# A change to a kernel

A Trainium2 kernel in Tile. Each change is traced through the code before it is run; then its result is given, and at the end why.

## The kernel

This version passes the check below. Parts that the changes do not touch are left out, as marked.

~~~python
from contextlib import ExitStack, nullcontext
import concourse.bass as bass
import concourse.tile as tile
from concourse import mybir
from concourse.masks import make_identity
from concourse._compat import with_exitstack
F32 = mybir.dt.float32
BF16 = mybir.dt.bfloat16
F32R = mybir.dt.float32r
AF = mybir.ActivationFunctionType
ALU = mybir.AluOpType
AX = mybir.AxisListType
P = 128
N_HEADS = 32
GROUP = 64
LN_EPS = 1e-5
RMS_EPS = 2.0**-23
MASKED = -3.0e38
@with_exitstack
def macaron_block(
    ctx: ExitStack,
    tc: tile.TileContext,
    x: bass.AP,
    wq_t: bass.AP,
    wk_t: bass.AP,
    wv_t: bass.AP,
    wo_t: bass.AP,
    w_gate_up: bass.AP,
    w_proj: bass.AP,
    out: bass.AP,
):
    nc = tc.nc
    B, T, D = x.shape
    FF = w_proj.shape[1]
    TB, DC, FC = T // P, D // P, FF // P
    DK = D // N_HEADS
    NG = P // 32
    const = ctx.enter_context(tc.tile_pool(name="const", bufs=1))
    small = ctx.enter_context(tc.tile_pool(name="small", bufs=4))
    dram = ctx.enter_context(tc.tile_pool(name="dram", bufs=1, space=bass.MemoryType.DRAM))
    ident = const.tile([P, P], F32, name="ident")
    make_identity(nc, ident)
    ident16 = const.tile([P, P], BF16, name="ident16")
    nc.vector.tensor_copy(ident16, ident)
    ones = const.tile([P, 1], F32, name="ones")
    nc.vector.memset(ones, 1.0)
    mhalf = const.tile([P, TB], F32, name="mhalf")
    nc.vector.memset(mhalf, -0.5)
    scale = 1.0 / float(DK) ** 0.5
    by_group = ident.rearrange("p (g r) -> p g r", r=32)
    half0 = const.tile([P, 1], F32, name="half0")
    half1 = const.tile([P, 1], F32, name="half1")
    at16 = const.tile([P, 1], F32, name="at16")
    at0 = const.tile([P, 1], F32, name="at0")
    nc.vector.tensor_reduce(half0, by_group[:, :, :DK], AX.XY, ALU.add)
    nc.vector.tensor_reduce(half1, by_group[:, :, DK:], AX.XY, ALU.add)
    nc.vector.tensor_reduce(at16, by_group[:, :, DK : DK + 1], AX.XY, ALU.add)
    nc.vector.tensor_reduce(at0, by_group[:, :, 0:1], AX.XY, ALU.add)
    scale0 = const.tile([P, 1], F32, name="scale0")
    scale1 = const.tile([P, 1], F32, name="scale1")
    nc.vector.tensor_scalar(scale0, half0, scale, None, ALU.mult)
    nc.vector.tensor_scalar(scale1, half1, scale, None, ALU.mult)
    window = const.tile([P, 2 * P], F32, name="window")
    nc.gpsimd.memset(window, 0.0)
    nc.gpsimd.affine_select(
        out=window, in_=window, compare_op=ALU.is_ge, fill=MASKED,
        base=P, pattern=[[-1, 2 * P]], channel_multiplier=1,
    )
    nc.gpsimd.affine_select(
        out=window, in_=window, compare_op=ALU.is_ge, fill=MASKED,
        base=0, pattern=[[1, 2 * P]], channel_multiplier=-1,
    )
# ... lines 73 to 78 stand in the diff
        return stack.enter_context(
            tc.tile_pool(name=name, bufs=bufs, space=space, reuse_waits="tile")
# ... lines 81 to 130 stand in the diff
        if split:
            xs = xspool.tile([P, 2, DC, T], F32R, tag="xs", name=f"xs_{name}")
        else:
            xs = xspool.tile([P, DC, T], F32, tag="xs", name=f"xs_{name}")
        mv = small.tile([P, TB, 2], F32, tag="mv", name=f"mv_{name}")
        rstd = small.tile([P, TB], F32, tag="nrstd", name=f"rstd_{name}")
        def statistics(t):
            st = small.tile([P, 6], F32, tag="st", name=f"st_{name}_{t}")
            nc.vector.bn_stats(st, xt[:, t, :])
            nc.vector.bn_aggr(mv[:, t, :], st)
            if t == TB - 1:
                var = small.tile([P, TB], F32, tag="nvar", name=f"var_{name}")
                nc.vector.tensor_scalar(var, mv[:, :, 1], LN_EPS, None, ALU.add)
                inv_sqrt(rstd, var)
        xns = {}
        def scaled(t):
            xns[t] = xnpool.tile([P, D], F32, tag="xn", name=f"xn_{name}_{t}")
            nc.vector.tensor_scalar(
                xns[t], xt[:, t, :], mv[:, t, 0:1], rstd[:, t : t + 1], ALU.subtract, ALU.mult
            )
        def transposed(t):
            xn = xns.pop(t)
            pt = psum.tile([P, DC, P], F32, tag=tag, name=f"ptn_{name}_{t}")
            for c in range(DC):
                nc.tensor.transpose(pt[:, c, :], xn[:, c * P : (c + 1) * P], ident)
            cols = slice(t * P, (t + 1) * P)
            if split:
                nc.scalar.copy(xs[:, 0, :, cols], pt)
                nc.vector.tensor_tensor(
                    xs[:, 1, :, cols], pt, xs[:, 0, :, cols].bitcast(F32), ALU.subtract
                )
            else:
# ... lines 163 to 306 stand in the diff
        xspool = pool(s, "xs_b", 2)
        xnpool = pool(s, "xn_b", 2)
        fixed = {
            name: pool(s, f"{name}_b", 1)
            for name in ("wv", "wq", "wk", "vones0", "negs", "wo", "vones1")
        }
        ring = pool(s, "ring_b", 4)
        probs = pool(s, "probs_b", 3)
        opool = pool(s, "o_b", 8)
        work = pool(s, "work_b", 3)
        ps_s = pool(s, "ps_s", 6, PSUM)
        ps_av = pool(s, "ps_av", 1, PSUM)
        ps_mm = pool(s, "ps_mm_b", 1, PSUM)
        xss, norms = {}, {}
        def row_loaded(b):
            xt = xpool.tile([P, TB, D], F32, tag="x", name=f"x_b{b}")
            nc.sync.dma_start(xt, rows_a[b])
            xss[b], *norms[b] = norm(xnpool, xspool, ps_s, "s", xt, False, f"b{b}")
        row_loaded(0)
        attn_w = {}
        for name, src in (("wv", wv_t), ("wq", wq_t), ("wk", wk_t), ("wo", wo_t)):
            attn_w[name] = fixed[name].tile([P, DC, D], F32, name=f"{name}_sb")
            nc.sync.dma_start(attn_w[name], src.rearrange("(c p) e -> p c e", p=P))
        vones = [
            fixed[f"vones{i}"].tile([P, TB, N_HEADS, 2 * DK], F32, name=f"vones{i}_sb")
            for i in range(2)
        ]
        negs = [fixed["negs"].tile([P, TB, P], F32, name=f"negs{i}") for i in range(2)]
        for tile_ in vones:
            nc.gpsimd.memset(tile_[:, :, :, DK:], 1.0)
        for tile_ in negs:
            nc.gpsimd.memset(tile_, 0.0)
        later, xrs = [], {}
        abTs, qs, ks, kz, pTs, avs, abs_, os_, oTs = {}, {}, {}, {}, {}, {}, {}, {}, {}
        NJ = DC
        units = B * NJ * TB
        def of(u):
            return u // TB // NJ, u // TB % NJ, u % TB
        def sum_of_products(name, pairs, done):
            space, tag = (ps_mm, "mm") if 0 <= u < units else (ps_s, "s")
            ps = space.tile([P, T], F32, tag=tag, name=name)
            for n, (lhs, rhs) in enumerate(pairs):
                nc.tensor.matmul(ps, lhs, rhs, start=(n == 0), stop=(n == len(pairs) - 1))
            done(ps)
        def project(w, b, j, done):
            cols = slice(j * P, (j + 1) * P)
            pairs = [(attn_w[w][:, k, cols], xss[b][:, k, :]) for k in range(DC)]
            sum_of_products(f"{w}_{b}_{j}", pairs, done)
        def queries(i):
            project("wq", i // NJ, i % NJ, lambda ps: queries_kept(i, ps))
        def queries_kept(i, ps):
            qs[i] = [ring.tile([P, T], F32, tag=f"q{h}", name=f"q{h}_{i}") for h in range(2)]
            nc.scalar.activation(qs[i][0], ps, AF.Copy, scale=scale0)
            nc.scalar.activation(qs[i][1], ps, AF.Copy, scale=scale1)
        def keys(i):
            project("wk", i // NJ, i % NJ, lambda ps: keys_kept(i, ps))
        def keys_kept(i, ps):
            ks[i] = ring.tile([P, T], F32, tag="k", name=f"k_{i}", bufs=3)
            nc.scalar.copy(ks[i], ps)
            kz[i] = {}
            later.extend([(i, 0, half0, at16), (i, 1, half1, at0)])
        def keys_of_head(i, h, kept, at):
            kz[i][h] = ring.tile([P, T], F32, tag=f"kz{h}", name=f"kz{h}_{i}")
            nc.gpsimd.tensor_scalar(kz[i][h], ks[i], kept, at, ALU.mult, ALU.add)
        def values(b, t):
            rows = slice(t * P, (t + 1) * P)
            pairs = [(xss[b][:, k, rows], attn_w["wv"][:, k, :]) for k in range(DC)]
            sum_of_products(
                f"wv_{b}_{t}", pairs,
                lambda ps: nc.vector.tensor_copy(
                    vones[b % 2][:, t, :, :DK], ps.rearrange("p (h d) -> p h d", d=DK)
                ),
            )
        def scores_tile(name):
            return [
                ps_s.tile([P, 2, 2 * P], F32, tag="s", name=f"{name}_{g}") for g in range(NG)
            ]
        def maxima(u):
            i, t = u // TB, u % TB
            n = 2 if t else 1
            at = slice((t + 1 - n) * P, (t + 1) * P)
            tiles = scores_tile(f"sm_{u}")
            for h in range(2):
                for g in range(NG):
                    r = slice(32 * g, 32 * g + 32)
                    nc.tensor.matmul(
                        tiles[g][:, h, : n * P], qs[i][h][r, t * P : (t + 1) * P], ks[i][r, at],
# ... lines 394 to 396 left out
            for g in range(NG):
                for h in range(2):
                    col = 32 * g + (DK if h == 0 else 0)
                    seen = work.tile([P, 2 * P], F32, tag="seen", name=f"seen_{u}_{g}_{h}", bufs=2)
                    nc.vector.tensor_tensor_reduce(
                        out=seen[:, : n * P], in0=tiles[g][:, h, : n * P],
                        in1=window[:, (2 - n) * P :], scale=-1.0, scalar=3.4e38,
                        op0=ALU.add, op1=ALU.min, accum_out=neg[:, t, col : col + 1],
                    )
        def subtract(i):
            pt = ps_s.tile([P, TB, P], F32, tag="s", name=f"neg_{i}")
            for t in range(TB):
                nc.tensor.transpose(pt[:, t, :], negs[i % 2][:, t, :], ident)
            flat = pt.rearrange("p t q -> p (t q)")
            for h, at in enumerate((at16, at0)):
                nc.vector.scalar_tensor_tensor(qs[i][h], flat, at, qs[i][h], ALU.mult, ALU.add)
        def probabilities(u):
            i, t = u // TB, u % TB
            n = min(2, TB - t)
            at = slice(t * P, (t + n) * P)
            tiles = scores_tile(f"sp_{u}")
            for h in range(2):
                for g in range(NG):
                    r = slice(32 * g, 32 * g + 32)
                    nc.tensor.matmul(
                        tiles[g][:, h, : n * P], kz[i][h][r, t * P : (t + 1) * P], qs[i][h][r, at],
# ... lines 423 to 425 left out
            for g in range(NG):
                under = pT[:, 2 * g : 2 * g + 2, : n * P]
                if g == 1:
                    nc.vector.tensor_scalar(
                        under, tiles[g][:, :, : n * P], -1.0, 0.0, ALU.mult, ALU.max
                    )
                else:
                    nc.scalar.activation(under, tiles[g][:, :, : n * P], AF.Relu, scale=-1.0)
            seen = pT[:, :, : n * P]
            nc.scalar.activation(seen, seen, AF.Exp, scale=-1.0)
            for m in range(n):
                half = pT[:, :, m * P : (m + 1) * P]
                sign = 1 if m == 0 else -1
                nc.gpsimd.affine_select(
                    out=half, in_=half, compare_op=ALU.is_ge, fill=0.0, base=0,
# ... lines 441 to 443 left out
        def weighted(u):
# ... lines 445 to 448 left out
            for h in range(2):
                blocks = [(t - 1, 1), (t, 0)] if t else [(t, 0)]
                for n, (block, m) in enumerate(blocks):
                    for g in range(NG):
                        nc.tensor.matmul(
# ... lines 454 to 456 left out
                            start=(n == 0), stop=(n == len(blocks) - 1),
                        )
            if t % 2 == 1:
                abs_[i] = work.tile([P, 2, 2, P], F32, tag="ab", name=f"ab_{u}", bufs=2)
                nc.scalar.copy(abs_[i], avs.pop(i))
        def turned(u):
            i, t = u // TB, u % TB
            pt = abTs[i] = ps_s.tile([P, 2, 2, P], F32, tag="s", name=f"abT_{u}")
            ab = abs_.pop(i)
            for m in range(2):
                for h in range(2):
                    nc.tensor.transpose(pt[:, m, h, :], ab[:, h, m, :], ident)
        def divided(u):
            i, t = u // TB, u % TB
            rows = abTs.pop(i).rearrange("p m h (g r) -> p (m h) g r", r=32)
            rden = small.tile([P, 4, NG, 1], F32, tag="rden", name=f"rden_{u}")
            nc.vector.reciprocal(rden, rows[:, :, :, DK : DK + 1])
            os_[i] = work.tile([P, 2, NG, 2, DK], F32, tag="o", name=f"o_{u}", bufs=2)
            for m in range(2):
                for h in range(2):
                    nc.vector.tensor_tensor(
                        os_[i][:, m, :, h, :], rows[:, 2 * m + h, :, :DK],
                        rden[:, 2 * m + h].to_broadcast([P, NG, DK]), ALU.mult,
                    )
        def turned_back(u):
            i, t = u // TB, u % TB
            if t == 1:
                oTs[i] = opool.tile([P, T], F32, tag="oT", name=f"oT_{i}")
            o = os_.pop(i)
            back = ps_s.tile([P, 2, P], F32, tag="s", name=f"oTp_{u}")
            for m in range(2):
                nc.tensor.transpose(
                    back[:, m, :], o[:, m].rearrange("p g h d -> p (g h d)"), ident
                )
            nc.scalar.copy(
                oTs[i][:, (t - 1) * P : (t + 1) * P], back.rearrange("p m q -> p (m q)")
            )
        def residual_loaded(b, t):
            xrs[b, t] = work.tile([P, D], F32, tag="xr", name=f"xr_{b}_{t}")
            nc.scalar.dma_start(xrs[b, t], rows_a[b][:, t, :])
        def output(b, t):
            xr = xrs.pop((b, t))
            rows = slice(t * P, (t + 1) * P)
            pairs = [(oTs[NJ * b + j][:, rows], attn_w["wo"][:, j, :]) for j in range(NJ)]
            def done(ps):
                nc.vector.tensor_tensor(xr, ps, xr, ALU.add)
                nc.sync.dma_start(rows_b[b][:, t, :], xr)
            sum_of_products(f"wo_{b}_{t}", pairs, done)
        AHEAD = 6
        row = NJ * TB
        engines = {
            mybir.EngineType.PE, mybir.EngineType.DVE, mybir.EngineType.Activation,
            mybir.EngineType.Pool,
        }
        s.enter_context(tc.manual_schedule(engines=engines))
        for u in range(-row - row // 2 - 2, units + row):
            i, t = u // TB, u % TB
            b, j = i // NJ, i % NJ
            if b == -2 and j == 2:
                with tc.high_priority():
                    if t == 0:
                        for block in range(TB):
                            norms[0][0](block)
                    for part in norms[0][1:]:
                        part(t)
            if 0 <= u < units:
                probabilities(u)
            if later:
                keys_of_head(*later.pop(0))
            if 0 <= u - 1 < units:
                weighted(u - 1)
            if t == 0 and 0 <= b - 1 < B:
# ... lines 529 to 531 left out
            if j in (1, 2) and 0 < b + 2 < B:
                norms[b + 2][j - 1](t)
            if 0 <= u - 1 + AHEAD < units and (u - 1 + AHEAD) % TB == TB - 1:
                subtract((u - 1 + AHEAD) // TB)
            if b == -1 and j >= 2 and t < 2:
                values(0, 2 * (j - 2) + t)
            if t == 0 and 0 < b + 1 < B:
                values(b + 1, j)
            if t == 1 and 0 <= b - 1 < B:
                output(b - 1, j)
            if t == 2 and 0 <= i + 3 < B * NJ:
                queries(i + 3)
            if t == 3 and 0 <= i + 3 < B * NJ:
                keys(i + 3)
            if j == 2 and 0 < b + 2 < B:
                norms[b + 2][2](t)
            if 0 <= u - 1 < units and (u - 1) % 2 == 1:
                turned(u - 1)
# ... lines 550 to 552 left out
            if j == 0 and t == 3 and 0 < b + 2 < B:
                row_loaded(b + 2)
        s.close()
    ffn_stage("a", lambda b: tokens(x, b), lambda b: rows_a[b], True)
    attention_stage()
    ffn_stage("c", lambda b: rows_b[b], lambda b: tokens(out, b), False)
def kernel(L0_attn_x, L0_attn_Wq, L0_attn_Wk, L0_attn_Wv, L0_attn_Wo, L0_ffn_w_gate_up, L0_ffn_w_proj):
# ... lines 560 to 563 left out
    arrays = {
        "x_dram": L0_attn_x,
        "wq_t_dram": np.asarray(L0_attn_Wq).T,
        "wk_t_dram": np.asarray(L0_attn_Wk).T,
        "wv_t_dram": np.asarray(L0_attn_Wv).T,
        "wo_t_dram": np.asarray(L0_attn_Wo).T,
# ... lines 570 to 573 left out
    args = [
        nc.dram_tensor(name, a.shape, mybir.dt.from_np(a.dtype), kind="ExternalInput").ap()
        for name, a in arrays.items()
    ]
    args.append(nc.dram_tensor("out_dram", arrays["x_dram"].shape, F32, kind="ExternalOutput").ap())
# ... lines 579 to 582 left out
~~~

## The check

Each version is built for the chip and then run in the instruction-level simulator with its race detector on. The run must end, and the outputs must be finite and agree with the reference within bounds. A version can fail by a data race, a semaphore race, a deadlock, NaN or inf, wrong values, a read of memory that it has not written, or a refusal by the build. The simulator fills memory that was never written with NaN and refuses most reads of bytes that still belong to an earlier tile. Tile gives a tile its slot at its first write; tiles of one tag take their slots in the order in which the code first writes them, while other ready work may be reordered; a deadlock over slots is found when the kernel is built.

## Change 1, to the kernel above

~~~diff
--- before.py
+++ after.py
@@ -73,6 +73,7 @@
     rows_a = [dram.tile([P, TB, D], F32, name=f"rows_a{b}") for b in range(B)]
     rows_b = [dram.tile([P, TB, D], F32, name=f"rows_b{b}") for b in range(B)]
     wgu_kept = [dram.tile([P, 2 * DC, P], F32, name=f"wgu_kept{c}") for c in range(FC)]
+    h_kept = [dram.tile([P, T], F32, name=f"h_kept{c}") for c in range(FC)]
     wp_kept = [dram.tile([P, 2, D], F32, name=f"wp_kept{u}") for u in range(FC // 2)]
     PSUM = bass.MemoryType.PSUM
     def pool(stack, name, bufs, space=bass.MemoryType.SB):
@@ -81,50 +82,65 @@
         )
     def tokens(hbm, b):
         return hbm[b].rearrange("(t p) d -> p t d", p=P)
-    def quantise(stage, ps_tr, src, dst, kept, blocks, name):
-        n0, n1 = src.shape[1], src.shape[2]
-        ng = n0 * n1 // GROUP
-        tiles = {}
-        def bf16(tag):
-            tiles[tag] = stage.tile([P, n0, n1], BF16, tag=f"q_{tag}", name=f"q_{tag}_{name}")
-            return tiles[tag]
+    class Quantised:
+        def __init__(self, stage, ps_tr, src, dst, kept, blocks, kind, name):
+            self.stage, self.ps_tr, self.src, self.dst, self.kept = stage, ps_tr, src, dst, kept
+            self.blocks, self.kind, self.name = blocks, kind, name
+            self.shape = [P, src.shape[1], src.shape[2]]
+            self.ahead = 2 if kind == "g" else 1
+            self.ng = src.shape[1] * src.shape[2] // GROUP
+        def bf16(self, tag, bufs=1):
+            return self.stage.tile(
+                self.shape, BF16, tag=f"q_{tag}", name=f"q_{tag}_{self.name}", bufs=bufs
+            )
+        @staticmethod
         def grouped(t):
             return t.rearrange("p a b -> p (a b)").rearrange("p (g e) -> p g e", e=GROUP)
-        def scales():
-            wf = stage.tile([P, n0, n1], F32, tag="wf", name=f"wf_{name}")
-            nc.sync.dma_start(wf, src)
-            mag = bf16("mag")
-            nc.scalar.activation(mag, wf, AF.Abs)
-            ssum = small.tile([P, ng], F32, tag="q_sum", name=f"qsum_{name}")
-            nc.vector.tensor_reduce(ssum, grouped(mag), AX.X, ALU.add)
-            sc = small.tile([P, ng], BF16, tag="q_sc", name=f"qsc_{name}")
-            nc.vector.tensor_scalar(sc, ssum, 1.0 / GROUP, 1e-8, ALU.mult, ALU.max)
-            nc.scalar.copy(grouped(bf16("step")), sc.unsqueeze(2).to_broadcast([P, ng, GROUP]))
-            nc.scalar.activation(bf16("sgn"), wf, AF.Sign)
-        def rest():
-            step, mag, sgn = (tiles[tag] for tag in ("step", "mag", "sgn"))
-            diff, keep = bf16("diff"), bf16("keep")
-            nc.vector.tensor_tensor(diff, step, mag, ALU.subtract)
-            nc.vector.tensor_tensor(keep, diff, mag, ALU.is_lt)
-            nc.vector.tensor_tensor(diff, mag, diff, ALU.add)
-            nc.vector.tensor_tensor(keep, keep, sgn, ALU.mult)
-            wt = mag
-            nc.vector.tensor_tensor(wt, diff, keep, ALU.mult)
-            pt = ps_tr.tile([P, len(blocks), P], BF16, tag="tr", name=f"ptq_{name}")
-            for n, (i, k) in enumerate(blocks):
-                nc.tensor.transpose(pt[:, n, :], wt[:, i, k * P : (k + 1) * P], ident16)
-            nc.scalar.copy(dst, pt)
-            nc.sync.dma_start(kept, dst.bitcast(F32))
-        return scales, rest
+        def load(self):
+            self.wf = self.stage.tile(self.shape, F32, tag="wf", name=f"wf_{self.name}", bufs=2)
+            nc.sync.dma_start(self.wf, self.src)
+        def magnitude_and_sign(self):
+            self.mag = self.bf16(f"mag_{self.kind}", self.ahead)
+            nc.scalar.activation(self.mag, self.wf, AF.Abs)
+            self.sgn = self.bf16(f"sgn_{self.kind}", self.ahead)
+            nc.scalar.activation(self.sgn, self.wf, AF.Sign)
+        def scales(self):
+            ssum = small.tile([P, self.ng], F32, tag="q_sum", name=f"qsum_{self.name}")
+            nc.vector.tensor_reduce(ssum, self.grouped(self.mag), AX.X, ALU.add)
+            self.sc = small.tile([P, self.ng], BF16, tag="q_sc", name=f"qsc_{self.name}")
+            nc.vector.tensor_scalar(self.sc, ssum, 1.0 / GROUP, 1e-8, ALU.mult, ALU.max)
+        def spread(self):
+            self.step = self.bf16(f"step_{self.kind}")
+            nc.scalar.copy(
+                self.grouped(self.step),
+                self.sc.unsqueeze(2).to_broadcast([P, self.ng, GROUP]),
+            )
+        def first_half(self):
+            self.diff, self.keep = self.bf16("diff"), self.bf16("keep")
+            nc.vector.tensor_tensor(self.diff, self.step, self.mag, ALU.subtract)
+            nc.vector.tensor_tensor(self.keep, self.diff, self.mag, ALU.is_lt)
+        def second_half(self):
+            nc.vector.tensor_tensor(self.diff, self.mag, self.diff, ALU.add)
+            nc.vector.tensor_tensor(self.keep, self.keep, self.sgn, ALU.mult)
+            self.wt = self.bf16("wt", 2)
+            nc.vector.tensor_tensor(self.wt, self.diff, self.keep, ALU.mult)
+        def turned(self):
+            pt = self.ps_tr.tile(
+                [P, len(self.blocks), P], BF16, tag="tr", name=f"ptq_{self.name}"
+            )
+            for n, (i, k) in enumerate(self.blocks):
+                nc.tensor.transpose(pt[:, n, :], self.wt[:, i, k * P : (k + 1) * P], ident16)
+            nc.scalar.copy(self.dst, pt)
+            nc.sync.dma_start(self.kept, self.dst.bitcast(F32))
     def quantise_gate_up(stage, ps_tr, wgu, c):
         src = w_gate_up.rearrange("(i c p) d -> c p i d", i=2, p=P)[c]
         blocks = [(i, k) for i in range(2) for k in range(DC)]
-        return quantise(stage, ps_tr, src, wgu[c], wgu_kept[c], blocks, f"gu{c}")
+        return Quantised(stage, ps_tr, src, wgu[c], wgu_kept[c], blocks, "g", f"gu{c}")
     def quantise_proj(stage, ps_tr, wp, u):
         src = w_proj.rearrange("(i p) h -> p i h", p=P)[:, :, 2 * P * u : 2 * P * (u + 1)]
         blocks = [(i, k) for k in range(2) for i in range(DC)]
         dst, kept = (t.rearrange("p k (i d) -> p (k i) d", d=P) for t in (wp[u], wp_kept[u]))
-        return quantise(stage, ps_tr, src, dst, kept, blocks, f"p{u}")
+        return Quantised(stage, ps_tr, src, dst, kept, blocks, "p", f"p{u}")
     def inv_sqrt(dst, src):
         nc.gpsimd.tensor_tensor(dst, src, mhalf, ALU.pow)
     def norm(xnpool, xspool, psum, tag, xt, split, name):
@@ -163,144 +179,272 @@
                 nc.scalar.copy(xs[:, :, cols], pt)
         return xs, statistics, scaled, transposed
     LAG = 2
-    def ffn(work, hpool, ps_acc, ps_mm, wgu, wp, xt, xs, name, chunk, ms=None):
-        ops = [ps_acc.tile([P, D], F32, tag="acc", name=f"o_{name}_{t}") for t in range(TB)]
-        sumsq = None if ms else work.tile([P, T], F32, tag="ss", name=f"ss_{name}", bufs=2)
-        hs = {}
-        for c in range(FC + LAG):
-            chunk(c)
-            if c < FC:
-                gu = []
-                for i in range(2):
-                    ps = ps_mm.tile([P, T], F32, tag="mm", name=f"gu_{name}_{c}_{i}")
-                    for k in range(DC):
-                        for s in range(2):
-                            nc.tensor.matmul(
-                                ps, wgu[c][:, i * DC + k, :], xs[:, s, k, :],
-                                start=(k == 0 and s == 0), stop=(k == DC - 1 and s == 1),
-                            )
-                    gu.append(ps)
-                sg = work.tile([P, T], F32, tag="w", name=f"sg_{name}_{c}")
-                nc.scalar.activation(sg, gu[0], AF.Silu)
-                h = work.tile([P, T], F32, tag="w", name=f"h_{name}_{c}")
-                nc.vector.tensor_tensor(h, gu[1], sg, ALU.mult)
-                hs[c] = hpool.tile([P, 2, T], F32R, tag="hs", name=f"hs_{name}_{c}")
-                nc.scalar.copy(hs[c][:, 0, :], h)
-                nc.vector.tensor_tensor(
-                    hs[c][:, 1, :], h, hs[c][:, 0, :].bitcast(F32), ALU.subtract
-                )
-                if ms:
-                    sq = work.tile([P, T], F32, tag="w", name=f"sq_{name}_{c}")
-                    nc.scalar.activation(sq, h, AF.Square)
-                    for t in range(TB):
-                        nc.tensor.matmul(
-                            ms[:, t : t + 1], sq[:, t * P : (t + 1) * P], ones,
-                            start=(c == 0 and t == 0), stop=(c == FC - 1 and t == TB - 1),
-                        )
-                elif c == 0:
-                    nc.gpsimd.tensor_tensor(sumsq, h, h, ALU.mult)
-                else:
-                    sq = work.tile([P, T], F32, tag="w", name=f"sq_{name}_{c}")
-                    nc.gpsimd.tensor_tensor(sq, h, h, ALU.mult)
-                    nc.gpsimd.tensor_tensor(sumsq, sumsq, sq, ALU.add)
-            if c >= LAG:
-                e = c - LAG
-                ht = hs.pop(e)
-                for t in range(TB):
-                    for s in range(2):
-                        nc.tensor.matmul(
-                            ops[t], ht[:, s, t * P : (t + 1) * P], wp[e // 2][:, e % 2, :],
-                            start=(e == 0 and s == 0), stop=(e == FC - 1 and s == 1),
-                        )
-        if not ms:
-            ms = ps_mm.tile([P, TB], F32, tag="mm", name=f"ms_{name}")
+    def ffn_stage(kind, source, target, first):
+        s = ExitStack()
+        EARLY = 11
+        wpools = [pool(s, f"weights0_{kind}", 1)]
+        xspools = [pool(s, f"xs0_{kind}", 1)]
+        xpool = pool(s, f"x_{kind}", 2)
+        xnpool = pool(s, f"xn_{kind}", 2)
+        wpools.append(pool(s, f"weights1_{kind}", 1))
+        xspools.append(pool(s, f"xs1_{kind}", 1))
+        wpool = pool(s, f"weights2_{kind}", 1)
+        hpool = pool(s, f"h_{kind}", 3)
+        work = pool(s, f"work_{kind}", 5)
+        if not first:
+            ps_tr = pool(s, f"ps_tr_{kind}", 2, PSUM)
+        ps_acc = pool(s, f"ps_acc_{kind}", 4, PSUM)
+        ps_mm = pool(s, f"ps_mm_{kind}", 2, PSUM)
+        if first:
+            ps_tr = pool(s, f"ps_tr_{kind}", 2, PSUM)
+        wgu = [
+            wpools[c >= EARLY].tile([P, 2 * DC, P], F32R, name=f"wgu_{kind}{c}")
+            for c in range(FC)
+        ]
+        wp = [wpool.tile([P, 2, D], F32R, name=f"wp_{kind}{u}") for u in range(FC // 2)]
+        xts, xss, norms = {}, {}, {}
+        def row_loaded(b):
+            xts[b] = xpool.tile([P, TB, D], F32, tag="x", name=f"x_{kind}{b}")
+            nc.sync.dma_start(xts[b], source(b))
+            xss[b], *norms[b] = norm(
+                xnpool, xspools[b % 2], ps_tr, "tr", xts[b], True, f"{kind}{b}"
+            )
+        def gate_or_up(b, c, i):
+            ps = ps_mm.tile([P, T], F32, tag="mm", name=f"gu_{kind}{b}_{c}_{i}")
+            for k in range(DC):
+                for part in range(2):
+                    nc.tensor.matmul(
+                        ps, wgu[c][:, i * DC + k, :], xss[b][:, part, k, :],
+                        start=(k == 0 and part == 0), stop=(k == DC - 1 and part == 1),
+                    )
+            return ps
+        def work_tile(what, b, c):
+            return work.tile([P, T], F32, tag="w", name=f"{what}_{kind}{b}_{c}")
+        def silu(b, c, gate):
+            sg = work_tile("sg", b, c)
+            nc.scalar.activation(sg, gate, AF.Silu)
+            return sg
+        def product(b, c, up, sg):
+            h = work_tile("h", b, c)
+            nc.vector.tensor_tensor(h, up, sg, ALU.mult)
+            return h
+        def high_term(b, c, h):
+            hs = hpool.tile([P, 2, T], F32R, tag="hs", name=f"hs_{kind}{b}_{c}")
+            nc.scalar.copy(hs[:, 0, :], h)
+            return hs
+        def low_term(h, hs):
+            nc.vector.tensor_tensor(hs[:, 1, :], h, hs[:, 0, :].bitcast(F32), ALU.subtract)
+        def outputs(b):
+            return [
+                ps_acc.tile([P, D], F32, tag="acc", name=f"o_{kind}{b}_{t}") for t in range(TB)
+            ]
+        def project(ops, e, hs):
+            for t in range(TB):
+                for part in range(2):
+                    nc.tensor.matmul(
+                        ops[t], hs[:, part, t * P : (t + 1) * P], wp[e // 2][:, e % 2, :],
+                        start=(e == 0 and part == 0), stop=(e == FC - 1 and part == 1),
+                    )
+        def sums_of(b, sumsq):
+            ms = ps_mm.tile([P, TB], F32, tag="mm", name=f"ms_{kind}{b}")
             for t in range(TB):
                 nc.tensor.matmul(
                     ms[:, t : t + 1], sumsq[:, t * P : (t + 1) * P], ones, start=True, stop=True
                 )
-        var = small.tile([P, TB], F32, tag="var", name=f"var_{name}")
-        nc.vector.tensor_scalar(var, ms, 1.0 / FF, RMS_EPS, ALU.mult, ALU.add)
-        rms = small.tile([P, TB], F32, tag="rstd", name=f"rms_{name}")
-        inv_sqrt(rms, var)
-        half = small.tile([P, TB], F32, tag="half", name=f"half_{name}")
-        nc.vector.tensor_scalar(half, rms, 0.5, None, ALU.mult)
-        for t in range(TB):
-            nc.vector.scalar_tensor_tensor(
-                xt[:, t, :], ops[t], half[:, t : t + 1], xt[:, t, :], ALU.mult, ALU.add
-            )
-    def ffn_stage(kind, source, target, first):
-        with ExitStack() as s:
-            EARLY = 11
-            wpools = [pool(s, f"weights0_{kind}", 1)]
-            xspools = [pool(s, f"xs0_{kind}", 1)]
-            xpool = pool(s, f"x_{kind}", 2)
-            xnpool = pool(s, f"xn_{kind}", 2)
-            wpools.append(pool(s, f"weights1_{kind}", 1))
-            xspools.append(pool(s, f"xs1_{kind}", 1))
-            wpool = pool(s, f"weights2_{kind}", 1)
-            hpool = pool(s, f"h_{kind}", 3)
-            work = pool(s, f"work_{kind}", 6)
-            if not first:
-                ps_tr = pool(s, f"ps_tr_{kind}", 2, PSUM)
-            ps_acc = pool(s, f"ps_acc_{kind}", 4, PSUM)
-            ps_mm = pool(s, f"ps_mm_{kind}", 2, PSUM)
-            if first:
-                ps_tr = pool(s, f"ps_tr_{kind}", 2, PSUM)
-            wgu = [
-                wpools[c >= EARLY].tile([P, 2 * DC, P], F32R, name=f"wgu_{kind}{c}")
-                for c in range(FC)
-            ]
-            wp = [wpool.tile([P, 2, D], F32R, name=f"wp_{kind}{u}") for u in range(FC // 2)]
-            xts, xss = {}, {}
-            def prepare(b):
-                xts[b] = xpool.tile([P, TB, D], F32, tag="x", name=f"x_{kind}{b}")
-                nc.sync.dma_start(xts[b], source(b))
-                xss[b], statistics, scaled, transposed = norm(
-                    xnpool, xspools[b % 2], ps_tr, "tr", xts[b], True, f"{kind}{b}"
+            return ms
+        def finish(b, ops, ms):
+            xt = xts[b]
+            var = small.tile([P, TB], F32, tag="var", name=f"var_{kind}{b}")
+            nc.vector.tensor_scalar(var, ms, 1.0 / FF, RMS_EPS, ALU.mult, ALU.add)
+            rms = small.tile([P, TB], F32, tag="rstd", name=f"rms_{kind}{b}")
+            inv_sqrt(rms, var)
+            half = small.tile([P, TB], F32, tag="half", name=f"half_{kind}{b}")
+            nc.vector.tensor_scalar(half, rms, 0.5, None, ALU.mult)
+            for t in range(TB):
+                nc.vector.scalar_tensor_tensor(
+                    xt[:, t, :], ops[t], half[:, t : t + 1], xt[:, t, :], ALU.mult, ALU.add
                 )
-                with tc.high_priority() if b == 0 else nullcontext():
+        def stored(b):
+            nc.scalar.dma_start(target(b), xts.pop(b))
+        def spread_norm(b, step, at):
+            if b >= B:
+                return
+            if step == at:
+                row_loaded(b)
+            for part, first_step in enumerate((at + 3, at + 8, at + 9)):
+                if first_step <= step < first_step + TB:
+                    norms[b][part](step - first_step)
+        def first_rows():
+            own = ExitStack()
+            ms = ps_tr.tile([P, TB], F32, tag="tr", name="ms_first")
+            stage = own.enter_context(tc.tile_pool(name="stage", bufs=1))
+            engines = {
+                mybir.EngineType.PE, mybir.EngineType.DVE, mybir.EngineType.Activation,
+            }
+            own.enter_context(tc.manual_schedule(engines=engines))
+            g = [quantise_gate_up(stage, ps_tr, wgu, c) for c in range(FC)]
+            pr = [quantise_proj(stage, ps_tr, wp, u) for u in range(FC // 2)]
+            order = [g[0], g[1], pr[0]]
+            for c in range(FC):
+                order += g[c + 2 : c + 3]
+                if c % 2 == 1:
+                    order += pr[(c + 1) // 2 : (c + 1) // 2 + 1]
+            waiting = list(order)
+            def begun(tile_):
+                tile_.magnitude_and_sign()
+                if waiting:
+                    waiting.pop(0).load()
+            def normed(b, t):
+                if t < TB:
+                    norms[b][1](t)
+                if t >= 1:
+                    norms[b][2](t - 1)
+            row_loaded(0)
+            waiting.pop(0).load()
+            waiting.pop(0).load()
+            row_loaded(1)
+            for t in range(TB):
+                norms[0][0](t)
+            begun(g[0])
+            g[0].scales()
+            g[0].spread()
+            for t in range(TB + 1):
+                normed(0, t)
+                if t == 1:
+                    begun(g[1])
+                if t == 2:
+                    g[0].first_half()
+            g[0].second_half()
+            g[0].turned()
+            g[1].scales()
+            g[1].spread()
+            begun(pr[0])
+            ops = outputs(0)
+            sumsq = work.tile([P, T], F32, tag="ss", name="ss_second", bufs=1)
+            hs, square = {}, None
+            for c in range(FC + LAG):
+                u, odd, d = c // 2, c % 2 == 1, c - LAG
+                if c < FC:
+                    gate0 = gate_or_up(0, c, 0)
+                    up0 = gate_or_up(0, c, 1)
+                    if c + 2 < FC:
+                        begun(g[c + 2])
+                    sg0 = silu(0, c, gate0)
+                    if c + 1 < FC:
+                        g[c + 1].first_half()
+                        g[c + 1].second_half()
+                    h0 = product(0, c, up0, sg0)
+                    if c + 1 < FC:
+                        g[c + 1].turned()
+                    hs[c] = high_term(0, c, h0)
+                    if odd:
+                        pr[u].first_half()
+                    else:
+                        pr[u].scales()
+                if c == FC + 1:
+                    project(ops, d, hs.pop(d))
+                if d >= 0:
+                    gate1 = gate_or_up(1, d, 0)
+                    up1 = gate_or_up(1, d, 1)
+                if c < FC:
+                    low_term(h0, hs[c])
+                    sq0 = work_tile("sq", 0, c)
+                    nc.scalar.activation(sq0, h0, AF.Square)
+                    if c + 2 < FC:
+                        g[c + 2].scales()
+                if d >= 0:
+                    sg1 = silu(1, d, gate1)
+                if c < FC:
+                    if not odd:
+                        pr[u].spread()
+                    if c + 2 < FC:
+                        g[c + 2].spread()
+                if c == FC + 1:
+                    finish(0, ops, ms)
+                if d >= 0:
+                    h1 = product(1, d, up1, sg1)
+                    nc.sync.dma_start(h_kept[d], h1)
+                    square = sumsq if d == 0 else work_tile("sq", 1, d)
+                    nc.scalar.activation(square, h1, AF.Square)
+                if c < FC:
+                    if odd:
+                        pr[u].second_half()
+                        if u + 1 < FC // 2:
+                            begun(pr[u + 1])
                     for t in range(TB):
-                        statistics(t)
+                        nc.tensor.matmul(
+                            ms[:, t : t + 1], sq0[:, t * P : (t + 1) * P], ones,
+                            start=(c == 0 and t == 0), stop=(c == FC - 1 and t == TB - 1),
+                        )
+                if c == 0:
                     for t in range(TB):
-                        scaled(t)
-                        transposed(t)
-            prepare(0)
-            for b in range(B):
-                with ExitStack() as own:
-                    stage, ms, name = None, None, f"{kind}{b}"
-                    if b == 0 and first:
-                        ms = ps_tr.tile([P, TB], F32, tag="tr", name="ms_first")
-                        stage = own.enter_context(tc.tile_pool(name="stage", bufs=2))
-                        order, parts = [], []
-                        for c in range(FC):
-                            order.append(("gu", c))
-                            if c >= LAG and c % 2 == 0:
-                                order.append(("p", (c - LAG) // 2))
-                        order.append(("p", FC // 2 - 1))
-                        for n, (what, k) in enumerate(order):
-                            if what == "gu":
-                                scales, rest = quantise_gate_up(stage, ps_tr, wgu, k)
-                            else:
-                                scales, rest = quantise_proj(stage, ps_tr, wp, k)
-                            parts.insert(max(2 * n - 1, 0), scales)
-                            parts.append(rest)
-                    def quantised(what):
-                        while len(order) * 2 - len(parts) < 2 * order.index(what) + 3 and parts:
-                            parts.pop(0)()
-                    def chunk(c):
-                        if b == 0 and first:
-                            if c < FC:
-                                quantised(("gu", c))
-                            if c >= LAG:
-                                quantised(("p", (c - LAG) // 2))
-                        elif b == 0 and c < FC:
-                            nc.sync.dma_start(wgu[c].bitcast(F32), wgu_kept[c])
-                            if c % 2 == 0:
-                                nc.sync.dma_start(wp[c // 2].bitcast(F32), wp_kept[c // 2])
-                        if c == FC // 2 and b + 1 < B:
-                            prepare(b + 1)
-                    ffn(work, hpool, ps_acc, ps_mm, wgu, wp, xts[b], xss.pop(b), name, chunk, ms)
-                nc.scalar.dma_start(target(b), xts.pop(b))
+                        norms[1][0](t)
+                if c == 1:
+                    for t in range(TB + 1):
+                        normed(1, t)
+                if not odd and u:
+                    pr[u - 1].turned()
+                if 0 <= d < FC - 1:
+                    project(ops, d, hs.pop(d))
+                if d >= 1:
+                    nc.vector.tensor_tensor(sumsq, sumsq, square, ALU.add)
+            ms = sums_of(1, sumsq)
+            ops = outputs(1)
+            kept = {}
+            for e in range(-2, FC):
+                if e + 2 < FC:
+                    kept[e + 2] = work_tile("back", 1, e + 2)
+                    nc.sync.dma_start(kept[e + 2], h_kept[e + 2])
+                if e >= 0:
+                    ht = high_term(1, e, kept[e])
+                    low_term(kept.pop(e), ht)
+                    project(ops, e, ht)
+                if e == 1:
+                    stored(0)
+                spread_norm(2, e, 2)
+            finish(1, ops, ms)
+            own.close()
+        def row(b):
+            ops = outputs(b)
+            sumsq = work.tile([P, T], F32, tag="ss", name=f"ss_{kind}{b}", bufs=1)
+            hs = {}
+            for c in range(FC + LAG):
+                if not first and b == 0 and c < FC:
+                    nc.sync.dma_start(wgu[c].bitcast(F32), wgu_kept[c])
+                    if c % 2 == 0:
+                        nc.sync.dma_start(wp[c // 2].bitcast(F32), wp_kept[c // 2])
+                spread_norm(b + 1, c, 3)
+                if c < FC:
+                    gate = gate_or_up(b, c, 0)
+                    up = gate_or_up(b, c, 1)
+                    sg = silu(b, c, gate)
+                    h = product(b, c, up, sg)
+                    hs[c] = high_term(b, c, h)
+                    low_term(h, hs[c])
+                    if c == 0:
+                        nc.gpsimd.tensor_tensor(sumsq, h, h, ALU.mult)
+                    else:
+                        sq = work_tile("sq", b, c)
+                        nc.gpsimd.tensor_tensor(sq, h, h, ALU.mult)
+                        nc.gpsimd.tensor_tensor(sumsq, sumsq, sq, ALU.add)
+                if c >= LAG:
+                    project(ops, c - LAG, hs.pop(c - LAG))
+            finish(b, ops, sums_of(b, sumsq))
+            stored(b)
+        if first:
+            first_rows()
+            stored(1)
+        else:
+            row_loaded(0)
+            with tc.high_priority():
+                for part in norms[0]:
+                    for t in range(TB):
+                        part(t)
+            row(0)
+            row(1)
+        for b in range(2, B):
+            row(b)
+        s.close()
     def attention_stage():
         s = ExitStack()
         xpool = pool(s, "x_b", 2)
~~~

### Trace

1. Hunks in order.
- `h_kept`: FC DRAM tiles [P, T].
- `quantise` becomes the class `Quantised`: tags `wf` (2), `mag_g`/`sgn_g` (2), `mag_p`/`sgn_p` (1), `step_g`/`step_p` (1), `diff`, `keep` (1), `wt` (2); PSUM tag `tr`.
- `ffn` is split into small functions; `work` goes from 6 to 5 and `ss` from 2 to 1.
- `first_rows` runs rows 0 and 1 interleaved under `manual_schedule` for PE, DVE and Activation.
- `row` runs the other rows, with `spread_norm` preparing the next row.
- Stage c prepares row 0 as `for part in norms[0]: for t in range(TB): part(t)`.

2. Sizes. DK is half of a 32-row group, so 16 and D = 512, DC = 4. With one bank per [P, T] fp32 tile, T = 512 and TB = 4. FC is not printed; 16 agrees with `EARLY = 11` and a nearly full SBUF.

3. Space. Before, stage held wf 2×4 KiB plus five bf16 tags 2×2 KiB, 28 KiB. After: wf 8 KiB plus 2+2+1+1+1+1+1+1+2 = 12 bf16 tiles, 24 KiB, so 32 KiB, or +4096 bytes. Work before: 6×2 + 2×2 = 16 KiB. After: 5×2 + 2 = 12 KiB, or −4096 bytes. The sums cancel exactly. PSUM stays 4+2+2 = 8 banks. `h_kept` is in DRAM.

4. Load order against use. `order` is g0, g1, p0, g2, g3, p1, g4, g5, p2 and so on. `begun` goes g0, g1, p0, then g[c+2] at each c, and p[u+1] at the end of odd c: the same sequence. Two loads precede the first `begun`, and each `begun` loads one after Abs and Sign have read its `wf`. Two slots therefore suffice, and every `wf` is loaded before its read.

5. Could a bf16 tag in a fixed engine order need a slot that is freed only later? At trip c, `begun(g[c+2])` needs `mag_g`: g[c+1] is live, and g[c] ended in `second_half` at trip c−1. `mag_p`: `pr[u].second_half()` stands before `begun(pr[u+1])`. `step_g`: `g[c+1].first_half()` stands before `g[c+2].spread()`. `step_p`: spread at even c, read at odd c. `diff`/`keep`: at odd c, g[c+1] has both halves before `pr[u].first_half()`, and pr[u] ends in the same trip. `wt`: pr[u−1] waits from odd c to the end of the next even trip, with one g tile beside it, two in all; at the next odd trip pr[u−1] is already turned. No cycle here.

6. Are weights written before use? g0 is turned before the loop and g[c+1] within trip c, before `gate_or_up(0, c+1, ...)`. For wp: at c = 2, `pr[0].turned()` stands just before `project(ops, 0, ...)`. At c = FC = 16, u = 8 and pr[7] is turned, then d = 14 is projected; at c = 17, d = 15 uses wp[7]. Every e from 0 to 15 is projected once, the last at `if c == FC + 1`, before `finish(0, ops, ms)`.

7. PSUM `mm`, two slots: gate0 and up0 are read by `silu` and `product` before gate1 and up1 are written, and those are read before the next trip. `tr`: `ms` takes one slot at c = 0 and keeps it until `finish(0)` at c = 17; the other serves each transpose group, whose copies follow at once. Row 1's `normed` at c = 1 runs through that one slot. `acc`: `outputs(1)` are first written after `finish(0)` has read the four banks.

8. Does `ms` keep its sums? Only c = 0, t = 0 carries `start`. The Trainium skill's PSUM page has the first-matmul flag clear bits over the whole bank on the written quadrants; the later columns then overwrite, and later trips add. No other tile lives in that bank meanwhile, so the group stays whole.

9. `hs`, three slots: at trip c, c−2, c−1 and c are live, while c−3 was projected at the end of trip c−1. `w`, five slots, up to six tiles per trip (sg0, h0, sq0, sg1, h1, sq1): it is enough that at the first write of sg0 h0 of c−1 and all before it are free, at that of h0 the same for sq0, at sq0 for sg1, at sg1 for h1, at h1 for sq1 (added at the end of c−1), and at sq1 for this trip's sg0. All are free by then.

10. Is `sumsq` written before it is added to? At d = 0, `square = sumsq` and Square writes it; the add starts at `if d >= 1`. After d = 15, `sums_of(1, sumsq)` reads it. Right.

11. `h_kept[d]` is stored from h1 at trip d+2 and read back at e = −2 and on, by tile name, so the DRAM dependency is tracked. Three `back` tiles at most are live, within five.

12. Row 2's preparation: `stored(0)` at e = 1, `row_loaded(2)` at e = 2, so the x slot is freed first. Statistics at 5–8, scaled at 10–13, transposed at 11–14; e reaches 15 with FC = 16. xs_0 was last read at c = 15. In `row`, transposed runs at 12–15 of 0–17. The two `xn` slots carry scaled(t) beside transposed(t−1).

13. Stage c: scaled runs for t = 0..3 before any transposed, with `xn` at two slots. Does scaled(2) wait for ever? It needs xn_0 freed by transposed(0), which stands later in the code. No manual schedule covers this stage: `own.close()` ended the first, and attention's `s.close()` ended the second. transposed(0) needs only xn_0, `ident` and a `tr` slot, so it is ready work that may go ahead of the blocked scaled(2). The tag order 0, 1, 2, 3 is kept. It closes.

14. New operands: ACT and DVE read PSUM, Pool gets SBUF only, and DMA gets DRAM and SBUF. The quantiser arithmetic is the old sequence with a new `wt` output in place of `mag`. `scores`-side code is unchanged.

15. Weighing: no slot cycle, unwritten read or changed sum was found. The riskiest new access is stage c's scaled(2) on a two-slot tag, closed by transposed(0) being free to go first. The forecast is a pass, with a deadlock at build as the remaining doubt.

Verdict before the run: it passes the check (chance of passing: 77 in 100).

### Result

The version passed the check.

## Why change 1 passed

A near version deadlocked:

~~~text
DeadlockException: Deadlock detected!
Tile x_a2_2178 (needed by I-2179, InstDMACopy from kernel.py::208) is waiting for a slot of tag 'x' of pool 'x_a' (bufs=2); all of that tag's slots are held by x_a0_216, x_a1_225.
Tile q_mag_p_p1_452 (needed by I-453, InstActivation from kernel.py::104) is waiting for a slot of tag 'q_mag_p' of pool 'stage' (bufs=1); all of that tag's slots are held by q_mag_p_p0_324.
Tile wf_gu5_456 (needed by I-457, InstDMACopy from kernel.py::101) is waiting for a slot of tag 'wf' of pool 'stage' (bufs=2); all of that tag's slots are held by wf_gu4_440, wf_p1_357.
[cut]
~~~

From that version to this one:

~~~diff
--- before.py
+++ after.py
@@ -334,6 +334,4 @@
                         g[c + 1].first_half()
                         g[c + 1].second_half()
-                    if odd and u + 1 < FC // 2:
-                        begun(pr[u + 1])
                     h0 = product(0, c, up0, sg0)
                     if c + 1 < FC:
@@ -372,4 +370,6 @@
                     if odd:
                         pr[u].second_half()
+                        if u + 1 < FC // 2:
+                            begun(pr[u + 1])
                     for t in range(TB):
                         nc.tensor.matmul(
~~~

The riskiest place is the one-slot tag `q_mag_p`: under `manual_schedule`, PE, DVE and Activation keep the written order. In this version `begun(pr[u + 1])` stands after `pr[u].second_half()`, the last reader of `pr[u].mag`. What DVE needs from Activation to reach that point, such as `high_term` for `low_term` and `sg1` for `product`, stands earlier on Activation. So the wait for the slot ends.

The near version had `begun(pr[u + 1])` before `h0 = product(...)`. At c = 1, Activation then meets the Abs of p1, which waits for the mag of p0: "all of that tag's slots are held by q_mag_p_p0_324". That slot is freed by `pr[0].second_half()` on DVE, which stands behind `low_term(h0, hs[c])`. `low_term` reads `hs[:, 0, :]`, which `high_term` writes on Activation behind the blocked Abs. The message names the tag and the holder; this cycle through `low_term` is read from the code.

The `wf` line follows: p1 keeps its `wf` until that Abs and Sign run, and `begun(pr[1])` loads gu5. The `x_a2` line is likely downstream too: x_a0 and x_a1 stay held while the rows stand still.

The rule is from the code and the message: in a fixed engine order, the last reader of a one-slot tag's tile must not depend on work queued behind the instruction waiting for that slot.

On a chip. No chip run of this version is shown, and a pass in the simulator leaves that open.

The trace in hindsight. The forecast was right. Step 5 decided it: it names "`pr[u].second_half()` stands before `begun(pr[u+1])`", the order the near version lacked. It did not follow the return path from DVE to Activation through `high_term` and `low_term`, so its closing is right but short. The counts in steps 3, 4, 6, 9 and 12 recount the same, given T = 512, D = 512 and FC = 16; FC rests on a guess, since the shapes are not printed. Step 13's open doubt, `scaled(2)` on a two-slot `xn` in stage c ahead of the transposes, is settled by the result: the build found no deadlock there.

To carry over. When a tile of a one-slot tag is started earlier in a manually ordered engine stream, check that the old tile's last reader on the other engine needs nothing queued behind the new tile's first write.
